# A change to a kernel

A Trainium2 kernel in raw Bass. Each change is traced through the code before it is run; then its result is given, and at the end why.

## The inputs

From the reference program:

~~~python
kernel_name = 'mk_cond_seq_d1_seqx_r4_e9ce3f'
~~~

The reference program's inputs, by name, type and shape:

~~~text
x: float32 [2, 1024, 288]
cond_1152: float32 [2, 288]
L0_cond_w_adaln: float32 [288, 1728]
L0_cond_b_adaln: float32 [1728]
L0_cond_w_qkv: float32 [288, 864]
L0_cond_b_qkv: float32 [864]
L0_cond_w_proj: float32 [288, 288]
L0_cond_b_proj: float32 [288]
L0_cond_w_gate: float32 [288, 4]
L0_cond_w1: float32 [4, 288, 1152]
L0_cond_b1: float32 [4, 1152]
L0_cond_w2: float32 [4, 1152, 288]
L0_cond_b2: float32 [4, 288]
~~~

## The kernel

This version passes the check below. Parts that the changes do not touch are left out, as marked.

~~~python
from contextlib import ExitStack
import concourse.bass as bass
from concourse import mybir
ALU = mybir.AluOpType
ACT = mybir.ActivationFunctionType
AX = mybir.AxisListType
F32 = mybir.dt.float32
F32R = mybir.dt.float32r
P = 128
B, N, C = 2, 1024, 288
T = B * N
NT = T // P
NH, HD = 16, 18
HP = 32
HA = HD + 1
GH = 4
NG = NH // GH
GG = B * NG
GC = GH * HD
HALF = N // 2
KT = N // P
QT = HALF // P
MOD = 6 * C
NE, H = 4, 1152
HT = H // P
CH = 512
NCH = T // CH
TCH = CH // P
# ... lines 29 to 32 left out
G_MSA, SH_MLP, SC_MLP, G_MLP = 0, C, 2 * C, 3 * C
PRODUCTS = [(0, 0, 0, 0), (0, 1, 0, 1), (0, 2, 0, 2), (0, 0, 1, 0), (0, 1, 1, 1), (1, 0, 0, 0), (1, 1, 0, 1)]
def f32(ap):
    return ap.bitcast(F32)
def split_weights(eng, hi, lo, raw, done):
    n = done[1]
    eng.tensor_copy(hi, raw).then_inc(done[0], 1)
    eng.wait_ge(done[0], n + 1)
    eng.tensor_tensor(lo, raw[:, 0:2], f32(hi[:, 0:2]), ALU.subtract).then_inc(done[0], 1)
    for i, q in enumerate((1, 3)):
        s = slice(q * HP, q * HP + REM)
        eng.wait_ge(done[0], n + 2 + i)
        eng.tensor_tensor(hi[s, 2], raw[s, 2], f32(hi[s, 2]), ALU.subtract).then_inc(done[0], 1)
    eng.wait_ge(done[0], n + 4)
def load_rows(eng, dst, w, sem):
    eng.dma_start(dst[:, 0:2], w[0:2 * P].rearrange("(k p) n -> p k n", p=P)).then_inc(sem, 16)
    for q in range(4):
        eng.dma_start(dst[q * HP:q * HP + REM, 2], w[2 * P:C]).then_inc(sem, 16)
LOADS = 5
def rounds(*stages, extra=None):
    for r in range(NT + max(d for d, _ in stages)):
        for d, stage in stages:
            if 0 <= r - d < NT:
                stage(r - d)
        if extra:
            extra(r)
def build_kernel(nc, x, cond, w_adaln, b_adaln, w_qkv, b_qkv, w_proj, b_proj, w_gate, w1, b1, w2, b2, out):
    outer = ExitStack()
    def sb(stack, name, shape, dt=F32):
        return stack.enter_context(nc.sbuf_tensor(name, shape, dt))
    def pb(stack, name, shape, dt=F32):
        return stack.enter_context(nc.psum_tensor(name, shape, dt))
    def sem(stack, name):
        return stack.enter_context(nc.semaphore(name))
# ... lines 67 to 70 left out
    with outer:
        x_hi = sb(outer, "x_hi", [P, 3, T], F32R)
        x_lo = sb(outer, "x_lo", [P, 2, T], F32R)
        mod_late = sb(outer, "mod_late", [P, B, 4 * C])
        ident = sb(outer, "ident", [P, P])
        half_neg = sb(outer, "half_neg", [P, NT])
        setup_and_attention = ExitStack()
        with setup_and_attention:
# ... lines 79 to 85 left out
            setup(nc, sb, pb, sem, xt, cond, w_adaln, b_adaln, w_qkv, b_qkv, x_hi, x_lo, mod_late, ident, half_neg, v_aug,
                  wqk)
            attention(nc, sb, pb, sem, w_qkv, x_hi, x_lo, ident, v_aug, wqk, o_dram)
        experts(nc, sb, pb, sem, xt, ot, o_dram, w_proj, b_proj, w_gate, w1, b1, w2, b2, x_hi, x_lo, mod_late, ident,
# ... lines 90 to 98 left out
def split_group_weights(eng, wqk, g):
    wqk_raw, wqk_hi, wqk_lo, _, w_ld, w_split, _ = wqk
    eng.wait_ge(w_ld, 16 * 6 * (g + 1))
    hi = wqk_hi[:, :, :, :, 0:HD].rearrange("p k a h d -> p (k a) h d")
    lo = wqk_lo[:, :, :, :, 0:HD].rearrange("p k a h d -> p (k a) h d")
    raw = wqk_raw[:].rearrange("p k a (h d) -> p (k a) h d", d=HD)
    eng.tensor_copy(hi, raw).then_inc(w_split, 1)
    eng.wait_ge(w_split, 4 * g + 1)
    eng.tensor_tensor(lo, raw[:, 0:4], f32(hi[:, 0:4]), ALU.subtract).then_inc(w_split, 1)
    for i, q in enumerate((1, 3)):
        r = slice(q * HP, q * HP + REM)
        eng.wait_ge(w_split, 4 * g + 2 + i)
        eng.tensor_tensor(hi[r, 4:6], raw[r, 4:6], f32(hi[r, 4:6]), ALU.subtract).then_inc(w_split, 1)
    eng.wait_ge(w_split, 4 * g + 4)
def setup(nc, sb, pb, sem, xt, cond, w_adaln, b_adaln, w_qkv, b_qkv, x_hi, x_lo, mod_late, ident, half_neg, v_aug,
          wqk):
    ctx = ExitStack()
    KC, KN = 96, 3
    wqk_raw, wqk_hi, wqk_lo, bqk, w_ld, _, bias_ld = wqk
    with ctx:
        mod_early = sb(ctx, "mod_early", [P, B, 2 * C])
        x_in = sb(ctx, "x_in", [P, NT, C])
# ... lines 121 to 129 left out
        stats = sb(ctx, "stats", [P, NT, 6])
        mv = sb(ctx, "mv", [P, NT, 2])
        veps = sb(ctx, "veps", [P, NT])
        rstd = sb(ctx, "rstd", [P, NT])
        shift = sb(ctx, "shift", [P, NT])
        xn = sb(ctx, "xn", [P, 2, C])
        xm = sb(ctx, "xm", [P, 2, C])
# ... lines 137 to 154 left out
        stat_ok = sem(ctx, "stat_ok")
        mv_ok = sem(ctx, "mv_ok")
# ... lines 157 to 159 left out
        xn_ok = sem(ctx, "xn_ok")
        xm_ok = sem(ctx, "xm_ok")
        h_ok = sem(ctx, "h_ok")
        rem_ok = sem(ctx, "rem_ok")
# ... lines 164 to 172 left out
        def _(sp):
            for b in range(B):
                sp.dma_start(cond_t[:, :, b], cond[b].rearrange("(k p) -> p k", p=KC)).then_inc(cond_ld, 16)
            for part, cols in enumerate((slice(0, EARLY), slice(EARLY, MOD))):
# ... lines 177 to 180 left out
                if part == 0:
                    for i in range(0, NT, 4):
                        sp.dma_start(x_in[:, i:i + 4], xt[:, i:i + 4]).then_inc(x_ld[i // 4], 16)
# ... lines 184 to 192 left out
        def _(pool):
            nc.gpsimd.memset(ident[:], 0.0).then_inc(const_ok, 1)
# ... lines 195 to 198 left out
            pool.wait_ge(wv_ld, 16 * LOADS)
# ... lines 200 to 204 left out
            for b in range(B):
                s = slice(b * KT, (b + 1) * KT)
                pool.wait_ge(veps_ok, b + 1)
                nc.gpsimd.tensor_tensor(rstd[:, s], veps[:, s], half_neg[:, s], ALU.pow).then_inc(rstd_ok, 1)
            def add_shift(t):
                pool.wait_ge(xm_ok, t + 1)
                if t >= 4:
                    pool.wait_ge(t_ok, t - 3)
                nc.gpsimd.tensor_tensor(h[:, t % 4, 0:C], xm[:, t % 2], mod_early[:, t // KT, SH_MSA:SH_MSA + C],
                                        ALU.add).then_inc(h_ok, 1)
# ... lines 215 to 218 left out
        def _(act):
# ... lines 220 to 224 left out
            def normalise(t):
                act.wait_ge(shift_ok, 2 * (t // KT) + 2)
                if t >= 2:
                    act.wait_ge(xm_ok, t - 1)
                nc.scalar.activation(xn[:, t % 2], x_in[:, t], ACT.Identity, scale=rstd[:, t:t + 1],
                                     bias=shift[:, t:t + 1]).then_inc(xn_ok, 1)
            def remainder(t):
                act.wait_ge(h_ok, t + 1)
                rem = h[:, t % 4, 2 * P:C].unsqueeze(1).broadcast_to([P, 3, REM])
                nc.scalar.copy(h[:, t % 4, C:3 * P].rearrange("p (q c) -> p q c", q=3), rem).then_inc(rem_ok, 1)
            def high_part(t):
                act.wait_ge(t_ok, t + 1)
                nc.scalar.copy(x_hi[:, :, t * P:(t + 1) * P], t_ps[t % 3][:]).then_inc(hi_ok, 1)
            rounds((5, high_part), (3, remainder), (0, normalise))
        @block.vector
        def _(dve):
# ... lines 241 to 243 left out
            nc.vector.tensor_scalar(sig[:], sig[:], 1.0, None, ALU.add).then_inc(silu_step, 1)
# ... lines 245 to 247 left out
            nc.vector.tensor_tensor(silu[:], cond_t[:], sig[:], ALU.mult).then_inc(silu_step, 1)
# ... lines 249 to 252 left out
            def moments(b):
                for t in range(b * KT, (b + 1) * KT):
                    dve.wait_ge(x_ld[t // 4], 16)
                    nc.vector.bn_stats(stats[:, t], x_in[:, t]).then_inc(stat_ok, 1)
                for t in range(b * KT, (b + 1) * KT):
                    dve.wait_ge(stat_ok, t + 1)
                    nc.vector.bn_aggr(mv[:, t], stats[:, t]).then_inc(mv_ok, 1)
                s = slice(b * KT, (b + 1) * KT)
                dve.wait_ge(mv_ok, (b + 1) * KT)
                nc.vector.tensor_scalar(veps[:, s], mv[:, s, 1], LN_EPS, None, ALU.add).then_inc(veps_ok, 1)
            def shifts(b):
                s = slice(b * KT, (b + 1) * KT)
                dve.wait_ge(rstd_ok, b + 1)
                nc.vector.tensor_tensor(shift[:, s], mv[:, s, 0], rstd[:, s], ALU.mult).then_inc(shift_ok, 1)
                dve.wait_ge(shift_ok, 2 * b + 1)
                nc.vector.tensor_scalar(shift[:, s], shift[:, s], -1.0, None, ALU.mult).then_inc(shift_ok, 1)
# ... lines 269 to 280 left out
            dve.wait_ge(mod_ok, 2 * B)
            dve.wait_ge(bv_ld, 16)
            def scale(t):
                dve.wait_ge(xn_ok, t + 1)
                if t >= 2:
                    dve.wait_ge(h_ok, t - 1)
                nc.vector.tensor_tensor(xm[:, t % 2], xn[:, t % 2], mod_early[:, t // KT, SC_MSA:SC_MSA + C],
                                        ALU.mult).then_inc(xm_ok, 1)
            def low_parts(t):
# ... lines 290 to 292 left out
                nc.vector.tensor_tensor(x_hi[2 * HP:P, 2, s], t_ps[t % 3][2 * HP:P, 2], f32(x_hi[2 * HP:P, 2, s]),
                                        ALU.subtract).then_inc(lo_ok, 1)
            def values(t):
                dve.wait_ge(v_mm, t + 1)
                nc.vector.tensor_tensor(v_aug[:, t, :, 0:HD], v_ps[t % 2][:, 0:C].rearrange("p (h d) -> p h d", d=HD),
                                        bv[:].rearrange("p (h d) -> p h d", d=HD), ALU.add).then_inc(v_ok, 1)
# ... lines 299 to 303 left out
        def _(pe):
            def modulation(i):
                b, j = MOD_BLOCKS[i]
                if i in (0, 2 * B):
                    pe.wait_ge(wa_ld[i // (2 * B)], 32)
                if i >= 3:
                    pe.wait_ge(mod_ok, i - 2)
                for k in range(KN):
                    rows = slice(0, KC + (k == KN - 1))
                    mm = nc.tensor.matmul(mod_ps[i % 3][:, 0:C], silu_b[rows, k, b], wa[rows, k, j * C:(j + 1) * C],
                                          start=(k == 0), stop=(k == KN - 1))
                mm.then_inc(mod_mm, 1)
# ... lines 316 to 320 left out
            def transposes(t):
                pe.wait_ge(rem_ok, t + 1)
                if t >= 3:
                    pe.wait_ge(lo_ok, t - 2)
                for k in range(3):
                    mm = nc.tensor.transpose(t_ps[t % 3][:, k], h[:, t % 4, k * P:(k + 1) * P], ident[:])
                mm.then_inc(t_ok, 1)
            def values(t):
# ... lines 329 to 331 left out
                for i, (xs, xk, ws, wk) in enumerate(PRODUCTS):
                    mm = nc.tensor.matmul(v_ps[t % 2][:, 0:C], (x_hi, x_lo)[xs][:, xk, t * P:(t + 1) * P],
                                          (wv_hi, wv_lo)[ws][:, wk], start=(i == 0), stop=(i == 6))
                mm.then_inc(v_mm, 1)
# ... lines 336 to 364 left out
def attention(nc, sb, pb, sem, w_qkv, x_hi, x_lo, ident, v_aug, wqk, o_dram):
    ctx = ExitStack()
    with ctx:
# ... lines 368 to 404 left out
        def low_part(eng, g, u):
            n = 4 * g + u
            half, a = u // 2, u % 2
            eng.wait_ge(proj_ok, n + 1)
            eng.tensor_tensor(parts[:, (Q_LO, K_LO)[a], half], proj_f[:, u % 2], f32(parts[:, (Q_HI, K_HI)[a], half]),
                              ALU.subtract).then_inc(parts_ok, 1)
# ... lines 411 to 413 left out
        def _(sp):
# ... lines 415 to 418 left out
            def load_stack(g):
# ... lines 420 to 424 left out
                for h in range(GH):
                    for q, kinds in enumerate((slice(Q_HI, K_HI + 1), slice(Q_HI, K_LO + 1, 2), slice(Q_LO, K_HI + 1, 2))):
                        sp.dma_start(f32(stack[s][q * HP:q * HP + n, h]).rearrange("p a b n -> p a (b n)"),
                                     f32(parts[h * HP:h * HP + n, kinds]).rearrange("p a b n -> p a (b n)"))\
                          .then_inc(stack_ld[h], 16)
            def load_rows_of_max(g, half):
# ... lines 431 to 435 left out
                for part, q in enumerate((0, 2)):
                    sp.dma_start(f32(stack[s][q * HP + HD:q * HP + HA, :, 0, half]),
                                 rows_dram[g, half, part].rearrange("(a h t) n -> a h (t n)", a=1, h=GH))\
                      .then_inc(rows_ld[half], 16)
            def store(g, half):
# ... lines 441 to 446 left out
            for g in range(GG):
# ... lines 448 to 452 left out
                else:
                    load_rows_of_max(g, 1)
                    store(g - 1, 1)
                if g + 1 < GG:
                    load_rows_of_max(g + 1, 0)
                store(g, 0)
                load_w(g + 3)
            store(GG - 1, 1)
# ... lines 461 to 463 left out
        def _(pool):
# ... lines 465 to 476 left out
        def _(act):
            act.sem_inc(exp_free, 2)
            act.wait_ge(bias_ld, 16 * 16)
            def project(g, u):
# ... lines 481 to 491 left out
            def out_of_bank(g, half):
                n = 2 * g + half
                act.wait_ge(pv_free, 2 + 16 * g + KT * (half + 1))
                if n >= 2:
                    act.wait_ge(out_mm, n - 1)
                nc.scalar.copy(o_sb[:, half], o_ps[:]).then_inc(o_evac, 1)
            for u in range(4):
                project(0, u)
            for g in range(GG):
                for st in range(STEPS):
                    for h in range(GH):
                        n = 64 * g + 4 * st + h
                        if h == 2:
                            if st == 0 and g >= 1:
                                out_of_bank(g - 1, 1)
                            if st == KT:
                                out_of_bank(g, 0)
                            if st >= 1:
                                for unit in plan(g)[1][st - 1]:
                                    project(*unit)
# ... lines 512 to 518 left out
        def _(dve):
# ... lines 520 to 527 left out
            def rows(g, half):
# ... lines 529 to 534 left out
                nc.vector.tensor_tensor(rows_lo[:, half], misc[0:GH * QT, 0:P], f32(rows_hi[:, half]),
                                        ALU.subtract).then_inc(rows_step, 1)
            def normalise(g, half):
                n = 2 * g + half
                o = misc[:].rearrange("p (t c) -> p t c", c=HP)
                dve.wait_ge(out_mm, n + 1)
                nc.vector.reciprocal(rsum[:, half], o[:, :, HD]).then_inc(rsum_ok, 1)
                dve.wait_ge(rsum_ok, n + 1)
                if g >= 1:
                    dve.wait_ge(out_st[half], 16 * g)
                nc.vector.tensor_tensor(o_norm[:, half], o[:, :, 0:HD],
                                        rsum[:, half].unsqueeze(2).broadcast_to([P, QT * GH, HD]),
                                        ALU.mult).then_inc(out_ok, 1)
# ... lines 548 to 552 left out
            for g in range(GG):
                for tiles, _, row_turns, out_turns in zip(*plan(g)):
# ... lines 555 to 558 left out
                    for turn in out_turns:
                        normalise(*turn)
            normalise(GG - 1, 1)
        @block.tensor
        def _(pe):
# ... lines 564 to 570 left out
            def project(g, u):
# ... lines 572 to 576 left out
                for i, (xs, xk, ws, wk) in enumerate(PRODUCTS):
                    w = (wqk_hi, wqk_lo)[ws][:, wk, a].rearrange("p h d -> p (h d)")
                    mm = nc.tensor.matmul(misc[:], w, (x_hi, x_lo)[xs][:, xk, tok:tok + HALF],
                                          start=(i == 0), stop=(i == 6))
                mm.then_inc(proj_mm, 1)
            def maximum(g, m):
# ... lines 583 to 587 left out
                for kh in range(2):
                    mm = nc.tensor.matmul(m_ps[m % 2][:, kh * HALF:(kh + 1) * HALF],
                                          stack[s][:, h, 0, half, qt * P:(qt + 1) * P], stack[s][:, h, 1, kh],
                                          start=True, stop=True)
                mm.then_inc(max_mm, 1)
            def rows(g, half):
# ... lines 594 to 596 left out
                nc.tensor.transpose(misc[0:GH * QT, 0:P], negmax[:, half, g % 2], ident[:]).then_inc(rows_mm, 1)
            def outputs(g, half):
# ... lines 599 to 601 left out
                for t in range(QT):
                    mm = nc.tensor.transpose(misc[:, t * P:(t + 1) * P], o_sb[:, half, t * P:(t + 1) * P], ident[:])
                mm.then_inc(out_mm, 1)
            def scores(g, st, heads):
                half, kt, s = st // KT, st % KT, g % 2
# ... lines 607 to 613 left out
            def values(g, st):
                half, kt = st // KT, st % KT
# ... lines 616 to 622 left out
                tile = (g // NG) * KT + kt
                for h in range(GH):
                    mm = nc.tensor.matmul(o_ps[h * HP:h * HP + HA], v_aug[:, tile, (g % NG) * GH + h],
                                          probs[:, st % 2, h], start=(kt == 0), stop=(kt == KT - 1))
                mm.then_inc(pv_free, 1)
            for u in range(4):
                project(0, u)
# ... lines 630 to 632 left out
            for g in range(GG):
                for st, (tiles, units, row_turns, out_turns) in enumerate(zip(*plan(g))):
# ... lines 635 to 650 left out
                    for unit in units:
                        project(*unit)
            values(GG - 1, STEPS - 1)
            outputs(GG - 1, 1)
def experts(nc, sb, pb, sem, xt, ot, o_dram, w_proj, b_proj, w_gate, w1, b1, w2, b2, x_hi, x_lo, mod_late, ident,
            half_neg):
    ctx = ExitStack()
    PIECE = 3 * P
    PIECES = 6
    x1_dram = nc.dram_tensor("x1_scratch", (P, NT, C), F32, kind="Internal").ap()
    with ctx:
        w1_hi = [sb(ctx, "w1_hi0", [P, 3, H], F32R)]
        w1_lo = [sb(ctx, "w1_lo0", [P, 2, H], F32R)]
        w2_hi = [sb(ctx, "w2_hi0", [P, HT, C], F32R)]
        w2_lo = [sb(ctx, "w2_lo0", [P, HT, C], F32R)]
        w_raw = sb(ctx, "w_raw", [P, 2, 3, PIECE])
        b1c = sb(ctx, "b1c", [P, NE, HT])
# ... lines 668 to 673 stand in the diff
        b2_ld = sem(ctx, "b2_ld")
        def load_piece(eng, e, i):
            n = PIECES * e + i
            buf = w_raw[:, i % 2]
            if n >= 2:
                eng.wait_ge(piece_ok, n - 1)
            if i < 3:
                c = slice(i * PIECE, (i + 1) * PIECE)
                eng.dma_start(buf[:, 0:2], w1[e, 0:2 * P, c].rearrange("(k p) n -> p k n", p=P))\
                   .then_inc(piece_ld[i % 2], 16)
                for q in range(4):
                    eng.dma_start(buf[q * HP:q * HP + REM, 2], w1[e, 2 * P:C, c]).then_inc(piece_ld[i % 2], 16)
            else:
# ... lines 687 to 724 stand in the diff
        wp_hi = sb(ctx, "wp_hi", [P, 3, C], F32R)
        wp_lo = sb(ctx, "wp_lo", [P, 2, C], F32R)
        wg_raw = sb(ctx, "wg_raw", [P, 3, NE])
# ... lines 728 to 747 stand in the diff
        top = sb(ctx, "top", [P, NT])
# ... lines 749 to 755 stand in the diff
        wp_ld = sem(ctx, "wp_ld")
        wg_ld = sem(ctx, "wg_ld")
# ... lines 758 to 763 stand in the diff
        orem_ok = sem(ctx, "orem_ok")
        to_mm = sem(ctx, "to_mm")
# ... lines 766 to 779 stand in the diff
        hi_ok = sem(ctx, "hi_ok2")
        lo_ok = sem(ctx, "lo_ok2")
# ... lines 782 to 787 stand in the diff
            def load(t):
# ... lines 789 to 795 stand in the diff
                sp.dma_start(x_in[:, t % 4], xt[:, t]).then_inc(xr_ld[t % 4], 16)
# ... lines 797 to 905 stand in the diff
                step += 1
                instruction.then_inc(gate_step, 1)
                dve.wait_ge(gate_step, step)
            dve.wait_ge(gate_mm, NT)
            then(nc.vector.tensor_copy(logits[:], gate_ps[:]))
            for e in range(NE):
                nc.vector.memset(rank[:, :, e], float(NE - 1 - e))
            pairs = [(i, j) for i in range(NE) for j in range(i + 1, NE)]
            for n, (i, j) in enumerate(pairs):
                then(nc.vector.tensor_tensor(ge[:, n], logits[:, :, i], logits[:, :, j], ALU.is_ge))
                then(nc.vector.tensor_tensor(rank[:, :, j], rank[:, :, j], ge[:, n], ALU.add))
                then(nc.vector.tensor_tensor(rank[:, :, i], rank[:, :, i], ge[:, n], ALU.subtract))
            then(nc.vector.tensor_reduce(top[:], logits[:], AX.X, ALU.max))
            then(nc.vector.tensor_tensor(shifted[:], logits[:], top[:].unsqueeze(2).broadcast_to([P, NT, NE]),
                                         ALU.subtract))
            dve.wait_ge(gexp_ok, 1)
            then(nc.vector.scalar_tensor_tensor(out=weight[:], in0=rank[:], scalar=2.0, in1=weight[:],
                                                op0=ALU.is_lt, op1=ALU.mult))
            then(nc.vector.tensor_reduce(wsum[:], weight[:], AX.X, ALU.add))
            then(nc.vector.reciprocal(wsum[:], wsum[:]))
            then(nc.vector.tensor_tensor(cw[:], weight[:], wsum[:].unsqueeze(2).broadcast_to([P, NT, NE]), ALU.mult))
        @block.tensor
# ... lines 928 to 946 stand in the diff
                pe.wait_ge(rem_ok, t + 1)
# ... lines 948 to 954 stand in the diff
                if t == 0:
                    pe.wait_ge(wg_ok, 4)
                for i, (xs, xk, ws, wk) in enumerate(PRODUCTS):
# ... lines 958 to 966 stand in the diff
    assert HT % RING == 0
    with ctx:
        hid = sb(ctx, "hid", [P, RING, CH])
        hid_hi = sb(ctx, "hid_hi", [P, RING, CH], F32R)
        hid_lo = sb(ctx, "hid_lo", [P, RING, CH], F32R)
        acc = sb(ctx, "acc", [P, NT, C])
        part = sb(ctx, "part", [P, TCH, C])
        x1 = sb(ctx, "x1_in", [P, 2, C])
        gated = sb(ctx, "gated", [P, 2, C])
        res = sb(ctx, "res", [P, 2, C])
        h_ps = [pb(ctx, f"h_ps{i}", [P, CH]) for i in range(RING)]
        y_ps = [pb(ctx, f"e_ps{i}", [P, 512]) for i in range(TCH)]
        up_mm = sem(ctx, "up_mm")
        gelu_ok = sem(ctx, "gelu_ok")
        hi_ok = sem(ctx, "hid_hi_ok")
        split_ok = sem(ctx, "split_ok")
# ... lines 983 to 990 left out
        def chunks(eng, e, body):
            if e < NE - 1:
                with eng.Fori(0, NCH) as c:
# ... lines 994 to 999 left out
        def _(sp):
            for e in range(1, NE):
                for i in range(PIECES):
                    load_piece(sp, e, i)
            for t in range(NT):
                if t >= 2:
                    sp.wait_ge(res_ok, t - 1)
                sp.dma_start(x1[:, t % 2], x1_dram[:, t]).then_inc(x1_ld[t % 2], 16)
                if t >= 1:
                    sp.wait_ge(res_ok, t)
                    sp.dma_start(ot[:, t - 1], res[:, (t - 1) % 2]).then_inc(out_st[(t - 1) % 2], 16)
            sp.wait_ge(res_ok, NT)
            sp.dma_start(ot[:, NT - 1], res[:, (NT - 1) % 2]).then_inc(out_st[(NT - 1) % 2], 16)
            for i in range(2):
                sp.wait_ge(out_st[i], 16 * NT // 2)
        @block.gpsimd
        def _(pool):
            pool.sem_inc(add_ok, TCH)
            for e in range(NE):
                for c in range(NCH):
                    if e + 1 < NE and c < 3:
# ... lines 1021 to 1027 stand in the diff
                        pool.wait_ge(bias_ok, n + 1)
                        pool.wait_ge(part_ok, TCH + n + 1)
                        nc.gpsimd.tensor_tensor(acc[:, tile], acc[:, tile], part[:, t], ALU.add).then_inc(add_ok, 1)
        @block.scalar
        def _(act):
            act.sem_inc(gelu_ok, RING)
            act.sem_inc(part_ok, TCH)
            act.wait_ge(b1_ld, 16)
            for e in range(NE):
                def chunk(c, n, e=e):
                    for ht in range(HT):
                        k = n * HT + ht
                        act.wait_ge(up_mm, k + 1)
                        act.wait_ge(split_ok, k + 1)
                        nc.scalar.activation(hid[:, ht % RING], h_ps[ht % RING][:], ACT.Gelu_apprx_tanh,
                                             bias=b1c[:, e, ht:ht + 1]).then_inc(gelu_ok, 1)
                    act.wait_ge(down_mm, RING + (n + 1) * HT)
                    for t in range(TCH):
                        act.wait_ge(add_ok, n * TCH + t + 1)
                        nc.scalar.activation(part[:, t], y_ps[t][:, 0:C], ACT.Copy,
                                             scale=cw[:, c * TCH + t, e:e + 1]).then_inc(part_ok, 1)
                chunks(act, e, chunk)
        @block.vector
        def _(dve):
            dve.sem_inc(split_ok, RING)
            dve.wait_ge(b2_ld, 16)
            def finish(tile):
                n = NT * (NE - 1) + tile
                dve.wait_ge(add_ok, TCH + n + 1)
                nc.vector.tensor_tensor(gated[:, tile % 2], acc[:, tile], mod_late[:, tile // KT, G_MLP:G_MLP + C],
                                        ALU.mult).then_inc(gated_ok, 1)
# ... lines 1059 to 1062 left out
                nc.vector.tensor_tensor(res[:, tile % 2], gated[:, tile % 2], x1[:, tile % 2], ALU.add)\
                  .then_inc(res_ok, 1)
            for e in range(NE):
                def chunk(c, n, e=e):
                    for ht in range(HT):
# ... lines 1068 to 1072 left out
                        nc.vector.tensor_tensor(hid_lo[:, ht % RING], hid[:, ht % RING], f32(hid_hi[:, ht % RING]),
                                                ALU.subtract).then_inc(split_ok, 1)
                        if 3 <= ht < 3 + TCH:
                            t = ht - 3
                            acc_t, cw_t = acc[:, c * TCH + t], cw[:, c * TCH + t, e:e + 1]
                            if e == 0:
                                nc.vector.tensor_scalar(acc_t, b2b[:, e], cw_t, None, ALU.mult).then_inc(bias_ok, 1)
                            else:
                                dve.wait_ge(add_ok, TCH + n * TCH + t + 1 - NT)
                                nc.vector.scalar_tensor_tensor(out=acc_t, in0=b2b[:, e], scalar=cw_t, in1=acc_t,
                                                               op0=ALU.mult, op1=ALU.add).then_inc(bias_ok, 1)
                        if e == NE - 1 and c >= 1 and ht in (2, 4, 6, 8):
# ... lines 1085 to 1089 left out
        def _(pe):
            pe.sem_inc(down_mm, RING)
            for e in range(NE):
                pe.wait_ge(piece_ok, PIECES * (e + 1))
                def chunk(c, n, e=e):
                    w1s, w2s = (w1_hi[e % 2], w1_lo[e % 2]), (w2_hi[e % 2], w2_lo[e % 2])
                    def up(ht):
                        k = n * HT + ht
                        pe.wait_ge(gelu_ok, k + 1)
                        for i, (xs, xk, ws, wk) in enumerate(PRODUCTS):
                            mm = nc.tensor.matmul(h_ps[ht % RING][:], w1s[ws][:, wk, ht * P:(ht + 1) * P],
                                                  (x_hi, x_lo)[xs][:, xk, bass.ds(c * CH, CH)],
                                                  start=(i == 0), stop=(i == 6))
                        mm.then_inc(up_mm, 1)
                    def down(ht):
                        k = n * HT + ht
                        pe.wait_ge(split_ok, RING + k + 1)
                        for t in range(TCH):
                            if ht == 0:
                                pe.wait_ge(part_ok, n * TCH + t + 1)
                            s = slice(t * P, (t + 1) * P)
                            for i, (hs, ws) in enumerate(((hid_hi, 0), (hid_hi, 1), (hid_lo, 0))):
                                mm = nc.tensor.matmul(y_ps[t][:, 0:C], hs[:, ht % RING, s], w2s[ws][:, ht],
                                                      start=(ht == 0 and i == 0), stop=(ht == HT - 1 and i == 2))
                        mm.then_inc(down_mm, 1)
# ... lines 1115 to 1123 left out
def kernel(**inputs):
# ... lines 1125 to 1133 left out
    out = nc.dram_tensor("out", (B, N, C), F32, kind="ExternalOutput").ap()
# ... lines 1135 to 1137 left out
~~~

## The check

Each version is built for the chip and then run in the instruction-level simulator with its race detector on. The run must end, and the outputs must be finite and agree with the reference within bounds. A version can fail by a data race, a semaphore race, a deadlock, NaN or inf, wrong values, a read of memory that it has not written, or a refusal by the build. The simulator fills memory that was never written with NaN and refuses most reads of bytes that still belong to an earlier tile.

## Change 1, to the kernel above

~~~diff
--- before.py
+++ after.py
@@ -668,6 +668,7 @@
         b2b = sb(ctx, "b2b", [P, NE, C])
         cw = sb(ctx, "cw", [P, NT, NE])
         piece_ld = [sem(ctx, f"piece_ld{i}") for i in range(2)]
+        piece_hi = sem(ctx, "piece_hi")
         piece_step = sem(ctx, "piece_step")
         piece_ok = sem(ctx, "piece_ok")
         b1_ld = sem(ctx, "b1_ld")
@@ -687,38 +688,42 @@
                 r = slice((i - 3) * PIECE, (i - 2) * PIECE)
                 eng.dma_start(buf[:, :, 0:C], w2[e, r].rearrange("(k p) n -> p k n", p=P))\
                    .then_inc(piece_ld[i % 2], 16)
-        def split_piece(pool, e, i):
-            loads = (LOADS, LOADS + LOADS, 2 * LOADS + 1) if i % 2 == 0 else (LOADS, LOADS + 1, LOADS + 2)
-            steps = 12 * e + (3 * i if i < 3 else 6 + i)
-            pool.wait_ge(piece_ld[i % 2], 16 * (loads[2] * e + loads[i // 2]))
-            raw = w_raw[:, i % 2]
+        def piece(e, i):
             if i < 3:
-                hi, lo = w1_hi[e % 2][:, :, i * PIECE:(i + 1) * PIECE], w1_lo[e % 2][:, :, i * PIECE:(i + 1) * PIECE]
-                nc.gpsimd.tensor_copy(hi, raw).then_inc(piece_step, 1)
-                pool.wait_ge(piece_step, steps + 1)
-                nc.gpsimd.tensor_tensor(lo, raw[:, 0:2], f32(hi[:, 0:2]), ALU.subtract).then_inc(piece_step, 1)
-                pool.wait_ge(piece_step, steps + 2)
-                nc.gpsimd.tensor_tensor(hi[HP:2 * HP, 2], raw[HP:2 * HP, 2], f32(hi[HP:2 * HP, 2]), ALU.subtract)\
-                  .then_inc(piece_step, 1)
-                pool.wait_ge(piece_step, steps + 3)
-                nc.gpsimd.tensor_tensor(hi[3 * HP:P, 2], raw[3 * HP:P, 2], f32(hi[3 * HP:P, 2]), ALU.subtract)\
-                  .then_inc(piece_ok, 1)
-                pool.wait_ge(piece_ok, PIECES * e + i + 1)
-            else:
-                hi, lo = (w[e % 2][:, 3 * (i - 3):3 * (i - 2)] for w in (w2_hi, w2_lo))
-                nc.gpsimd.tensor_copy(hi, raw[:, :, 0:C]).then_inc(piece_step, 1)
-                pool.wait_ge(piece_step, steps + 1)
-                nc.gpsimd.tensor_tensor(lo, raw[:, :, 0:C], f32(hi), ALU.subtract).then_inc(piece_ok, 1)
+                c = slice(i * PIECE, (i + 1) * PIECE)
+                return w_raw[:, i % 2], w1_hi[e % 2][:, :, c], w1_lo[e % 2][:, :, c]
+            r = slice(3 * (i - 3), 3 * (i - 2))
+            return w_raw[:, i % 2, :, 0:C], w2_hi[e % 2][:, r], w2_lo[e % 2][:, r]
+        def high_piece(copy, eng, e, i):
+            loads = (LOADS, 2 * LOADS, 2 * LOADS + 1) if i % 2 == 0 else (LOADS, LOADS + 1, LOADS + 2)
+            eng.wait_ge(piece_ld[i % 2], 16 * (loads[2] * e + loads[i // 2]))
+            raw, hi, _ = piece(e, i)
+            copy(hi, raw).then_inc(piece_hi, 1)
+        def low_piece(pool, e, i):
+            pool.wait_ge(piece_hi, PIECES * e + i + 1)
+            raw, hi, lo = piece(e, i)
+            if i >= 3:
+                nc.gpsimd.tensor_tensor(lo, raw, f32(hi), ALU.subtract).then_inc(piece_ok, 1)
+                return
+            steps = 6 * e + 2 * i
+            nc.gpsimd.tensor_tensor(lo, raw[:, 0:2], f32(hi[:, 0:2]), ALU.subtract).then_inc(piece_step, 1)
+            pool.wait_ge(piece_step, steps + 1)
+            nc.gpsimd.tensor_tensor(hi[HP:2 * HP, 2], raw[HP:2 * HP, 2], f32(hi[HP:2 * HP, 2]), ALU.subtract)\
+              .then_inc(piece_step, 1)
+            pool.wait_ge(piece_step, steps + 2)
+            nc.gpsimd.tensor_tensor(hi[3 * HP:P, 2], raw[3 * HP:P, 2], f32(hi[3 * HP:P, 2]), ALU.subtract)\
+              .then_inc(piece_ok, 1)
+            pool.wait_ge(piece_ok, PIECES * e + i + 1)
         between(nc, sb, pb, sem, xt, o_dram, w_proj, b_proj, w_gate, b1, b2, x_hi, x_lo, mod_late, ident, half_neg,
-                x1_dram, b1c, b2b, cw, b1_ld, b2_ld, load_piece, split_piece, PIECES)
+                x1_dram, b1c, b2b, cw, b1_ld, b2_ld, load_piece, high_piece, low_piece, PIECES)
         w1_hi.append(sb(ctx, "w1_hi1", [P, 3, H], F32R))
         w1_lo.append(sb(ctx, "w1_lo1", [P, 2, H], F32R))
         w2_hi.append(sb(ctx, "w2_hi1", [P, HT, C], F32R))
         w2_lo.append(sb(ctx, "w2_lo1", [P, HT, C], F32R))
         mixture(nc, sb, pb, sem, ot, x_hi, x_lo, mod_late, x1_dram, w1_hi, w1_lo, w2_hi, w2_lo, b1c, b2b, cw,
-                b1_ld, b2_ld, piece_ok, load_piece, split_piece, PIECES)
+                b1_ld, b2_ld, piece_ok, load_piece, high_piece, low_piece, PIECES)
 def between(nc, sb, pb, sem, xt, o_dram, w_proj, b_proj, w_gate, b1, b2, x_hi, x_lo, mod_late, ident, half_neg,
-            x1_dram, b1c, b2b, cw, b1_ld, b2_ld, load_piece, split_piece, PIECES):
+            x1_dram, b1c, b2b, cw, b1_ld, b2_ld, load_piece, high_piece, low_piece, PIECES):
     ctx = ExitStack()
     with ctx:
         wp_raw = sb(ctx, "wp_raw", [P, 3, C])
@@ -728,20 +733,20 @@
         wg_hi = sb(ctx, "wg_hi", [P, 3, NE], F32R)
         wg_lo = sb(ctx, "wg_lo", [P, 2, NE], F32R)
         bp = sb(ctx, "bp", [P, C])
+        bpg = sb(ctx, "bpg", [P, B, C])
         o_in = sb(ctx, "o_in", [P, 4, 3 * P])
         x_in = sb(ctx, "xr", [P, 4, C])
-        ot_hi = sb(ctx, "ot_hi", [P, 2, 3, P], F32R)
-        ot_lo = sb(ctx, "ot_lo", [P, 2, 2, P], F32R)
-        y = sb(ctx, "y", [P, 2, C])
+        ot_hi = sb(ctx, "ot_hi", [P, 3, 3, P], F32R)
+        ot_lo = sb(ctx, "ot_lo", [P, 3, 2, P], F32R)
+        xb = sb(ctx, "xb", [P, 4, C])
         gy = sb(ctx, "gy", [P, 2, C])
         x1 = sb(ctx, "x1", [P, 4, C])
         stats = sb(ctx, "stats2", [P, 2, 6])
         mv = sb(ctx, "mv2", [P, 4, 2])
         veps = sb(ctx, "veps2", [P, NT])
         rstd = sb(ctx, "rstd2", [P, NT])
-        xn = sb(ctx, "xn2", [P, 2, C])
-        xm = sb(ctx, "xm2", [P, 2, C])
-        h = sb(ctx, "h2", [P, 2, 3 * P])
+        xc = sb(ctx, "xc", [P, 3, C])
+        h = sb(ctx, "h2", [P, 4, 3 * P])
         logits = sb(ctx, "logits", [P, NT, NE])
         rank = sb(ctx, "rank", [P, NT, NE])
         ge = sb(ctx, "ge", [P, 6, NT])
@@ -749,7 +754,7 @@
         shifted = sb(ctx, "shifted", [P, NT, NE])
         weight = sb(ctx, "weight", [P, NT, NE])
         wsum = sb(ctx, "wsum", [P, NT])
-        to_ps = [pb(ctx, f"to_ps{i}", [P, 3, P]) for i in range(2)]
+        to_ps = [pb(ctx, f"to_ps{i}", [P, 3, P]) for i in range(3)]
         y_ps = [pb(ctx, f"y_ps{i}", [P, 512]) for i in range(2)]
         tx_ps = [pb(ctx, f"tx_ps{i}", [P, 3, P]) for i in range(2)]
         gate_ps = pb(ctx, "gate_ps", [P, NT, NE])
@@ -758,6 +763,7 @@
         bp_ld = sem(ctx, "bp_ld")
         wp_ok = sem(ctx, "wp_ok")
         wg_ok = sem(ctx, "wg_ok")
+        bpg_ok = sem(ctx, "bpg_ok")
         o_ld = [sem(ctx, f"o_ld{i}") for i in range(4)]
         xr_ld = [sem(ctx, f"xr_ld{i}") for i in range(4)]
         x1_st = [sem(ctx, f"x1_st{i}") for i in range(4)]
@@ -766,14 +772,14 @@
         ohi_ok = sem(ctx, "ohi_ok")
         olo_ok = sem(ctx, "olo_ok")
         y_mm = sem(ctx, "y_mm")
-        y_ok = sem(ctx, "y_ok")
+        xb_ok = sem(ctx, "xb_ok")
         gy_ok = sem(ctx, "gy_ok")
         x1_ok = sem(ctx, "x1_ok")
-        stat_step = sem(ctx, "stat_step2")
+        stat_ok = sem(ctx, "stat_ok2")
+        mv_ok = sem(ctx, "mv_ok2")
         veps_ok = sem(ctx, "veps_ok2")
         rstd_ok = sem(ctx, "rstd_ok2")
-        xn_ok = sem(ctx, "xn_ok2")
-        xm_ok = sem(ctx, "xm_ok2")
+        xc_ok = sem(ctx, "xc_ok")
         h_ok = sem(ctx, "h_ok2")
         rem_ok = sem(ctx, "rem_ok2")
         tx_mm = sem(ctx, "tx_mm")
@@ -782,6 +788,11 @@
         gate_mm = sem(ctx, "gate_mm")
         gate_step = sem(ctx, "gate_step")
         gexp_ok = sem(ctx, "gexp_ok")
+        def pieces(first, what):
+            def extra(r):
+                if r >= first and (r - first) % 3 == 0 and (r - first) // 3 < PIECES:
+                    what((r - first) // 3)
+            return extra
         block = ctx.enter_context(nc.Block())
         @block.sync
         def _(sp):
@@ -789,7 +800,7 @@
                 b, half, qt = t // KT, (t % KT) // QT, t % QT
                 if t >= 4:
                     sp.wait_ge(to_mm, t - 3)
-                    sp.wait_ge(x1_ok, t - 3)
+                    sp.wait_ge(xb_ok, t - 3)
                 sp.dma_start(o_in[:, t % 4, 0:C].rearrange("p (g c) -> p g c", g=NG),
                              o_dram[b * NG:(b + 1) * NG, half, :, qt * GC:(qt + 1) * GC]
                              .rearrange("g p c -> p g c")).then_inc(o_ld[t % 4], 16)
@@ -797,109 +808,107 @@
             def store(t):
                 sp.wait_ge(x1_ok, t + 1)
                 sp.dma_start(x1_dram[:, t], x1[:, t % 4]).then_inc(x1_st[t % 4], 16)
-            load_rows(sp, wp_raw, w_proj, wp_ld)
-            rounds((0, load), (4, store))
+            rounds((7, store), (0, load), extra=pieces(2, lambda i: load_piece(sp, 0, i)))
             for i in range(4):
                 sp.wait_ge(x1_st[i], 16 * (NT // 4))
         @block.gpsimd
         def _(pool):
-            pool.wait_ge(wp_ld, 16 * LOADS)
-            split_weights(pool, wp_hi[:], wp_lo[:], wp_raw[:], (wp_ok, 0))
-            pool.wait_ge(wg_ld, 16 * LOADS)
-            split_weights(pool, wg_hi[:], wg_lo[:], wg_raw[:], (wg_ok, 0))
+            for b in range(B):
+                pool.wait_ge(bp_ld, 16)
+                nc.gpsimd.tensor_tensor(bpg[:, b], bp[:], mod_late[:, b, G_MSA:G_MSA + C], ALU.mult)\
+                  .then_inc(bpg_ok, 1)
+            pool.wait_ge(bpg_ok, B)
+            def gated_bias(t):
+                pool.wait_ge(xr_ld[t % 4], 16 * (t // 4 + 1))
+                if t >= 4:
+                    pool.wait_ge(x1_ok, t - 3)
+                nc.gpsimd.tensor_tensor(xb[:, t % 4], x_in[:, t % 4], bpg[:, t // KT], ALU.add).then_inc(xb_ok, 1)
             def add_x(t):
-                pool.wait_ge(xr_ld[t % 4], 16 * (t // 4 + 1))
                 pool.wait_ge(gy_ok, t + 1)
+                pool.wait_ge(xb_ok, t + 1)
                 if t >= 4:
                     pool.wait_ge(x1_st[t % 4], 16 * (t // 4))
-                    pool.wait_ge(xn_ok, t - 3)
-                nc.gpsimd.tensor_tensor(x1[:, t % 4], x_in[:, t % 4], gy[:, t % 2], ALU.add).then_inc(x1_ok, 1)
+                    pool.wait_ge(xc_ok, t - 3)
+                nc.gpsimd.tensor_tensor(x1[:, t % 4], xb[:, t % 4], gy[:, t % 2], ALU.add).then_inc(x1_ok, 1)
             def root(t):
                 pool.wait_ge(veps_ok, t + 1)
                 nc.gpsimd.tensor_tensor(rstd[:, t:t + 1], veps[:, t:t + 1], half_neg[:, t:t + 1], ALU.pow)\
                   .then_inc(rstd_ok, 1)
-            def shift(t):
-                pool.wait_ge(xm_ok, t + 1)
-                if t >= 2:
-                    pool.wait_ge(tx_mm, t - 1)
-                nc.gpsimd.tensor_tensor(h[:, t % 2, 0:C], xm[:, t % 2], mod_late[:, t // KT, SH_MLP:SH_MLP + C],
-                                        ALU.add).then_inc(h_ok, 1)
-            rounds((1, add_x), (2, root), (3, shift))
-            for i in range(PIECES):
-                split_piece(pool, 0, i)
+            rounds((10, root), (6, add_x), (1, gated_bias), extra=pieces(5, lambda i: low_piece(pool, 0, i)))
         @block.scalar
         def _(act):
+            load_rows(act, wp_raw, w_proj, wp_ld)
             load_rows(act, wg_raw, w_gate, wg_ld)
             act.dma_start(bp[:], b_proj.rearrange("(a n) -> a n", a=1).broadcast_to([P, C])).then_inc(bp_ld, 16)
-            def remainder(src, t, buf):
+            act.dma_start(b1c[:], b1.rearrange("e (t p) -> p e t", p=P)).then_inc(b1_ld, 16)
+            act.dma_start(b2b[:], b2.rearrange("(a e) n -> a e n", a=1).broadcast_to([P, NE, C])).then_inc(b2_ld, 16)
+            def remainder(src, buf):
                 rem = src[:, buf, 2 * P:C].unsqueeze(1).broadcast_to([P, 3, REM])
                 return nc.scalar.copy(src[:, buf, C:3 * P].rearrange("p (q c) -> p q c", q=3), rem)
             def attn_remainder(t):
                 act.wait_ge(o_ld[t % 4], 16 * (t // 4 + 1))
-                if t >= 4:
-                    act.wait_ge(to_mm, t - 3)
-                remainder(o_in, t, t % 4).then_inc(orem_ok, 1)
+                remainder(o_in, t % 4).then_inc(orem_ok, 1)
             def attn_high(t):
                 act.wait_ge(to_mm, t + 1)
-                if t >= 2:
-                    act.wait_ge(y_mm, t - 1)
-                nc.scalar.copy(ot_hi[:, t % 2], to_ps[t % 2][:]).then_inc(ohi_ok, 1)
+                if t >= 3:
+                    act.wait_ge(y_mm, t - 2)
+                nc.scalar.copy(ot_hi[:, t % 3], to_ps[t % 3][:]).then_inc(ohi_ok, 1)
             def x_remainder(t):
                 act.wait_ge(h_ok, t + 1)
-                remainder(h, t, t % 2).then_inc(rem_ok, 1)
+                remainder(h, t % 4).then_inc(rem_ok, 1)
             def x_high(t):
                 act.wait_ge(tx_mm, t + 1)
                 nc.scalar.copy(x_hi[:, :, t * P:(t + 1) * P], tx_ps[t % 2][:]).then_inc(hi_ok, 1)
-            rounds((0, attn_remainder), (0, attn_high), (3, x_remainder), (4, x_high))
-            for i in range(3):
-                load_piece(act, 0, i)
-            act.dma_start(b1c[:], b1.rearrange("e (t p) -> p e t", p=P)).then_inc(b1_ld, 16)
-            act.dma_start(b2b[:], b2.rearrange("(a e) n -> a e n", a=1).broadcast_to([P, NE, C])).then_inc(b2_ld, 16)
-            for i in range(3, PIECES):
-                load_piece(act, 0, i)
+            rounds((14, x_high), (12, x_remainder), (2, attn_high), (0, attn_remainder),
+                   extra=pieces(4, lambda i: high_piece(nc.scalar.copy, act, 0, i)))
             act.wait_ge(gate_step, 1 + 18 + 2)
             nc.scalar.activation(weight[:], shifted[:], ACT.Exp).then_inc(gexp_ok, 1)
         @block.vector
         def _(dve):
+            dve.wait_ge(wp_ld, 16 * LOADS)
+            split_weights(dve, wp_hi[:], wp_lo[:], wp_raw[:], (wp_ok, 0))
+            dve.wait_ge(wg_ld, 16 * LOADS)
+            split_weights(dve, wg_hi[:], wg_lo[:], wg_raw[:], (wg_ok, 0))
             def attn_low(t):
                 dve.wait_ge(ohi_ok, t + 1)
-                nc.vector.tensor_tensor(ot_lo[:, t % 2], to_ps[t % 2][:, 0:2], f32(ot_hi[:, t % 2, 0:2]), ALU.subtract)
-                nc.vector.tensor_tensor(ot_hi[2 * HP:P, t % 2, 2], to_ps[t % 2][2 * HP:P, 2],
-                                        f32(ot_hi[2 * HP:P, t % 2, 2]), ALU.subtract).then_inc(olo_ok, 1)
-            def bias_and_gate(t):
+                nc.vector.tensor_tensor(ot_lo[:, t % 3], to_ps[t % 3][:, 0:2], f32(ot_hi[:, t % 3, 0:2]), ALU.subtract)
+                nc.vector.tensor_tensor(ot_hi[2 * HP:P, t % 3, 2], to_ps[t % 3][2 * HP:P, 2],
+                                        f32(ot_hi[2 * HP:P, t % 3, 2]), ALU.subtract).then_inc(olo_ok, 1)
+            def gate(t):
                 dve.wait_ge(y_mm, t + 1)
-                if t == 0:
-                    dve.wait_ge(bp_ld, 16)
-                nc.vector.tensor_tensor(y[:, t % 2], y_ps[t % 2][:, 0:C], bp[:], ALU.add).then_inc(y_ok, 1)
-                dve.wait_ge(y_ok, t + 1)
                 if t >= 2:
                     dve.wait_ge(x1_ok, t - 1)
-                nc.vector.tensor_tensor(gy[:, t % 2], y[:, t % 2], mod_late[:, t // KT, G_MSA:G_MSA + C],
+                nc.vector.tensor_tensor(gy[:, t % 2], y_ps[t % 2][:, 0:C], mod_late[:, t // KT, G_MSA:G_MSA + C],
                                         ALU.mult).then_inc(gy_ok, 1)
             def moments(t):
                 dve.wait_ge(x1_ok, t + 1)
-                nc.vector.bn_stats(stats[:, t % 2], x1[:, t % 4]).then_inc(stat_step, 1)
-                dve.wait_ge(stat_step, 2 * t + 1)
-                nc.vector.bn_aggr(mv[:, t % 4], stats[:, t % 2]).then_inc(stat_step, 1)
-                dve.wait_ge(stat_step, 2 * t + 2)
+                nc.vector.bn_stats(stats[:, t % 2], x1[:, t % 4]).then_inc(stat_ok, 1)
+            def mean_and_variance(t):
+                dve.wait_ge(stat_ok, t + 1)
+                nc.vector.bn_aggr(mv[:, t % 4], stats[:, t % 2]).then_inc(mv_ok, 1)
+            def variance_and_centre(t):
+                dve.wait_ge(mv_ok, t + 1)
                 nc.vector.tensor_scalar(veps[:, t:t + 1], mv[:, t % 4, 1:2], LN_EPS, None, ALU.add)\
                   .then_inc(veps_ok, 1)
-            def normalise(t):
+                nc.vector.scalar_tensor_tensor(out=xc[:, t % 3], in0=x1[:, t % 4], scalar=mv[:, t % 4, 0:1],
+                                               in1=mod_late[:, t // KT, SC_MLP:SC_MLP + C],
+                                               op0=ALU.subtract, op1=ALU.mult).then_inc(xc_ok, 1)
+            def modulate(t):
+                dve.wait_ge(xc_ok, t + 1)
                 dve.wait_ge(rstd_ok, t + 1)
-                nc.vector.tensor_scalar(xn[:, t % 2], x1[:, t % 4], mv[:, t % 4, 0:1], rstd[:, t:t + 1],
-                                        ALU.subtract, ALU.mult).then_inc(xn_ok, 1)
-                dve.wait_ge(xn_ok, t + 1)
-                if t >= 2:
-                    dve.wait_ge(h_ok, t - 1)
-                nc.vector.tensor_tensor(xm[:, t % 2], xn[:, t % 2], mod_late[:, t // KT, SC_MLP:SC_MLP + C],
-                                        ALU.mult).then_inc(xm_ok, 1)
+                if t >= 4:
+                    dve.wait_ge(tx_mm, t - 3)
+                nc.vector.scalar_tensor_tensor(out=h[:, t % 4, 0:C], in0=xc[:, t % 3], scalar=rstd[:, t:t + 1],
+                                               in1=mod_late[:, t // KT, SH_MLP:SH_MLP + C],
+                                               op0=ALU.mult, op1=ALU.add).then_inc(h_ok, 1)
             def x_low(t):
                 s = slice(t * P, (t + 1) * P)
                 dve.wait_ge(hi_ok, t + 1)
                 nc.vector.tensor_tensor(x_lo[:, :, s], tx_ps[t % 2][:, 0:2], f32(x_hi[:, 0:2, s]), ALU.subtract)
                 nc.vector.tensor_tensor(x_hi[2 * HP:P, 2, s], tx_ps[t % 2][2 * HP:P, 2], f32(x_hi[2 * HP:P, 2, s]),
                                         ALU.subtract).then_inc(lo_ok, 1)
-            rounds((0, attn_low), (1, bias_and_gate), (2, moments), (3, normalise), (4, x_low))
+            rounds((15, x_low), (11, modulate), (9, variance_and_centre), (8, mean_and_variance), (7, moments),
+                   (5, gate), (3, attn_low))
             step = 0
             def then(instruction):
                 nonlocal step
@@ -928,19 +937,19 @@
         def _(pe):
             def attn_transposes(t):
                 pe.wait_ge(orem_ok, t + 1)
-                if t >= 2:
-                    pe.wait_ge(olo_ok, t - 1)
+                if t >= 3:
+                    pe.wait_ge(olo_ok, t - 2)
                 for k in range(3):
-                    mm = nc.tensor.transpose(to_ps[t % 2][:, k], o_in[:, t % 4, k * P:(k + 1) * P], ident[:])
+                    mm = nc.tensor.transpose(to_ps[t % 3][:, k], o_in[:, t % 4, k * P:(k + 1) * P], ident[:])
                 mm.then_inc(to_mm, 1)
             def project(t):
                 pe.wait_ge(olo_ok, t + 1)
                 if t == 0:
                     pe.wait_ge(wp_ok, 4)
                 if t >= 2:
-                    pe.wait_ge(y_ok, t - 1)
+                    pe.wait_ge(gy_ok, t - 1)
                 for i, (xs, xk, ws, wk) in enumerate(PRODUCTS):
-                    mm = nc.tensor.matmul(y_ps[t % 2][:, 0:C], (ot_hi, ot_lo)[xs][:, t % 2, xk], (wp_hi, wp_lo)[ws][:, wk],
+                    mm = nc.tensor.matmul(y_ps[t % 2][:, 0:C], (ot_hi, ot_lo)[xs][:, t % 3, xk], (wp_hi, wp_lo)[ws][:, wk],
                                           start=(i == 0), stop=(i == 6))
                 mm.then_inc(y_mm, 1)
             def x_transposes(t):
@@ -948,7 +957,7 @@
                 if t >= 2:
                     pe.wait_ge(lo_ok, t - 1)
                 for k in range(3):
-                    mm = nc.tensor.transpose(tx_ps[t % 2][:, k], h[:, t % 2, k * P:(k + 1) * P], ident[:])
+                    mm = nc.tensor.transpose(tx_ps[t % 2][:, k], h[:, t % 4, k * P:(k + 1) * P], ident[:])
                 mm.then_inc(tx_mm, 1)
             def gate(t):
                 pe.wait_ge(lo_ok, t + 1)
@@ -958,9 +967,9 @@
                     mm = nc.tensor.matmul(gate_ps[:, t], (x_hi, x_lo)[xs][:, xk, t * P:(t + 1) * P],
                                           (wg_hi, wg_lo)[ws][:, wk], start=(i == 0), stop=(i == 6))
                 mm.then_inc(gate_mm, 1)
-            rounds((0, attn_transposes), (1, project), (4, x_transposes), (5, gate))
+            rounds((16, gate), (13, x_transposes), (4, project), (1, attn_transposes))
 def mixture(nc, sb, pb, sem, ot, x_hi, x_lo, mod_late, x1_dram, w1_hi, w1_lo, w2_hi, w2_lo, b1c, b2b, cw,
-            b1_ld, b2_ld, piece_ok, load_piece, split_piece, PIECES):
+            b1_ld, b2_ld, piece_ok, load_piece, high_piece, low_piece, PIECES):
     ctx = ExitStack()
     RING = 3
     LAG = 2
@@ -1021,7 +1030,8 @@
                         if c == 0 and e >= 1:
                             pool.wait_ge(down_mm, RING + HT * NCH * e)
                         for i in (2 * c, 2 * c + 1):
-                            split_piece(pool, e + 1, i)
+                            high_piece(nc.gpsimd.tensor_copy, pool, e + 1, i)
+                            low_piece(pool, e + 1, i)
                     for t in range(TCH):
                         tile = TCH * c + t
                         n = NT * e + tile
~~~

### Trace

1. Diff in order, no judgement.
 - New semaphore `piece_hi`. `split_piece` becomes `piece`, `high_piece` (the copy, on an engine passed in) and `low_piece` (Pool). `steps` becomes `6 * e + 2 * i`.
 - `between` and `mixture` signatures follow.
 - Buffers: `bpg` is new, `ot_hi`/`ot_lo` go to 3 slots, `y` becomes `xb` (4 slots), `xn`/`xm` become `xc` (3 slots), `h` goes to 4 slots, `to_ps` to 3 banks.
 - Semaphores: `bpg_ok`, `xb_ok`, `stat_ok`, `mv_ok`, `xc_ok` are new; `y_ok`, `stat_step`, `xn_ok`, `xm_ok` go.
 - `pieces(first, what)` builds an `extra` hook for `rounds`.
 - SP: stages `(7, store), (0, load)` with piece loads; `load` waits on `xb_ok`.
 - Pool: `bpg`, then `(10, root), (6, add_x), (1, gated_bias)` with low pieces.
 - ACT: constant loads moved up, stages `(14, 12, 2, 0)` with high pieces.
 - DVE: the weight splits, then stages 15, 11, 9, 8, 7, 5, 3.
 - PE: stages 16, 13, 4, 1 with slot changes.
 - `mixture` calls `high_piece` then `low_piece` on Pool.

2. Piece counts. Even `i` uses thresholds 5, 10, 11 and odd `i` uses 5, 6, 7, with per-expert totals 11 and 7. The loads are 5 each for i = 0, 1, 2 and 1 each for i = 3, 4, 5, so even gives 5+5+1 = 11 and odd 5+1+1 = 7. These match. `piece_hi` rises once per piece, and `low_piece` waits for `6e + i + 1`. `piece_step` rises twice for each i < 3, so 6 per expert: i = 2, e = 1 starts at 10 and waits for 11 and 12. Consistent.

3. Can a load overwrite a `w_raw` slot still being read? Piece n waits `piece_ok >= n - 1`, so piece n-2 has had its last low step; that step followed `piece_hi`, so the ACT copy has also finished reading. Closed by `eng.wait_ge(piece_ok, n - 1)`.

4. Piece schedule. SP loads piece i in round 2+3i, ACT copies it in round 4+3i, Pool finishes it in round 5+3i. SP's piece 2 in round 8 needs Pool's piece 0 in round 5. The hook adds no backward dependency by itself.

5. PSUM and space. `to_ps` 3, `y_ps` 2, `tx_ps` 2 and `gate_ps` 1 are eight banks; `[P, 3, P]` fp32 is 1536 bytes and fits one 2 KiB bank. The Trainium skill's page on PSUM gives eight banks per partition, so exactly full. SBUF growth: `bpg` 2304, `ot_hi` 1536, `ot_lo` 1024, `xb` over `y` 2304, `xc` for `xn`+`xm` -1152, `h` 3072: 9088 bytes. `between` stays near 160 KiB by the printed shapes, well short of 208 KiB.

6. Operands. `gated_bias`, `add_x` and `bpg` on Pool touch SBUF only. `gate` on DVE has one PSUM input, `y_ps`, and one SBUF input. The two `scalar_tensor_tensor` calls take `[P, 1]` fp32 pointer scalars from SBUF. All legal.

7. SP against the rest. `load(4)` in round 4 waits `to_mm >= 1`, which PE's `attn_transposes(0)` gives in round 1, and `xb_ok >= 1`, which Pool's `gated_bias(0)` gives in round 1. Both lie earlier. The wait removed from `attn_remainder` (`to_mm, t - 3`) is covered, since `o_ld` for tile t follows the SP wait on `to_mm`.

8. Pool's own order, run by hand with `rounds((10, root), (6, add_x), (1, gated_bias), ...)`, where a stage runs for tile r - d:
 - r = 1: `gated_bias(0)`, no slot wait.
 - r = 2, 3, 4: `gated_bias(1)`, `(2)`, `(3)`, no slot wait, filling `xb` slots 1, 2, 3.
 - r = 5: `add_x` would take tile -1 and is skipped; `gated_bias(4)` runs, then `low_piece` for piece 0.
 - r = 6: `add_x(0)`, then `gated_bias(5)`.

9. Question: what does `gated_bias(4)` wait for? It has `if t >= 4:` and `pool.wait_ge(x1_ok, t - 3)`, so `x1_ok >= 1`. The increments of `x1_ok`: `add_x` has `.then_inc(x1_ok, 1)`, and no other printed line of `between` raises it; no `sem_inc` primes it. The first increment therefore comes from `add_x(0)`, which Pool itself issues in round 6, behind the wait of round 5.

10. Could Pool pass that wait another way? The wait sits on Pool's single instruction stream; the Trainium skill's overview page says each engine has its own instruction stream and program counter, so `add_x(0)` cannot be reached while the earlier wait blocks. Distance check: `xb` has 4 slots, `gated_bias` runs 6 - 1 = 5 rounds ahead of `add_x`, and `add_x` precedes `gated_bias` inside a round. Tile t is prepared in round t+1, while the freeing of its slot by `add_x(t - 4)` stands in round t+2. The lead is one slot too long.

11. What stalls behind it. DVE can reach `gate(0)` and raise `gy_ok` to 1, and `gate(1)` to 2; `gate(2)` waits `x1_ok >= 1`. DVE's `moments(0)`, in round 7, would also wait there. SP's `store(0)` in round 7 waits `x1_ok >= 1`. Piece 0's low half is never issued, as it follows the stuck wait. Nothing outside Pool can raise `x1_ok`.

12. Same test on the other slot waits, briefly. `add_x(4)` (r = 10) needs `xc_ok >= 1` from DVE round 9 and `x1_st[0]` from SP round 7. `modulate(4)` (r = 15) needs `tx_mm >= 1` from PE round 13. `attn_high(3)` (r = 5) needs `y_mm >= 1` from PE round 4. `gate(2)` (r = 7) needs `x1_ok >= 1` from Pool round 6. `xc` slot 0 is rewritten for tile 3 on DVE in round 12, behind the wait for `mv_ok >= 4`, and `modulate(0)` read it in round 11, ahead of `mean_and_variance(3)`, which raises `mv_ok` to 4. Those all point backward; only `gated_bias` points forward.

13. Races before the stall. In the first rounds, `o_in` and `x_in` are covered by `o_ld`/`xr_ld`, `bpg` by `bpg_ok >= 2`, and the `ot_*` slots by `ohi_ok`, `olo_ok` and `y_mm`. None is open in tiles 0 to 3.

14. Weighing. The piece bookkeeping, banks, space and operands hold. The Pool wait in `gated_bias(4)` depends on a later instruction of the same queue on every schedule. The forecast is that Pool stops in round 5 and the kernel never ends.

Verdict before the run: it deadlocks (chance of passing: 3 in 100).

### Result

The version deadlocked.

~~~text
DeadlockException: Deadlock detected!
simulate(): machine quiescent with 12 timeline(s) still parked — deadlock:
  Core 0: PL waits for an instruction of its own.
  The program has branches, so an instruction said to be still to come may never run.
  Core 0: PL is stuck at I-6345 (TensorTensor, kernel.py:825): x1_ok (Sem192) is 0 and must be >= 1. PL I-6355 (TensorTensor, kernel.py:832) would add 1, but comes 5 instructions after this wait, on the same engine; 15 more instructions would add to it.
  Core 0: ACT is stuck at I-6557 (TensorCopy, kernel.py:847): o_ld3 (Sem176) is 16 and must be >= 32. SP I-6248 (DMACopy, kernel.py:804) would add 16, but comes 2 instructions after I-6245, where SP is stuck; 2 more instructions would add to it.
  Core 0: SP is stuck at I-6245 (DMACopy, kernel.py:810): x1_ok (Sem192) is 0 and must be >= 1. PL I-6355 (TensorTensor, kernel.py:832) would add
~~~

## Trying a fix

Steps 8 to 10 found it: PL's I-6345 is the `x1_ok >= 1` wait of `gated_bias(4)`, ahead of `add_x(0)`, I-6355. ACT's `o_ld3` and SP's I-6245 follow; the message is cut. Moving `gated_bias` one round later keeps four slots enough.

~~~diff
--- before.py
+++ after.py
@@ -835,5 +835,5 @@
                 nc.gpsimd.tensor_tensor(rstd[:, t:t + 1], veps[:, t:t + 1], half_neg[:, t:t + 1], ALU.pow)\
                   .then_inc(rstd_ok, 1)
-            rounds((10, root), (6, add_x), (1, gated_bias), extra=pieces(5, lambda i: low_piece(pool, 0, i)))
+            rounds((10, root), (6, add_x), (2, gated_bias), extra=pieces(5, lambda i: low_piece(pool, 0, i)))
         @block.scalar
         def _(act):
~~~

Now `gated_bias(4)` falls in round 6, after `add_x(0)` of that round, so its wait points backward. SP's `load(4)` in round 4 needs `xb_ok` from Pool round 2, still earlier, and `add_x(0)` finds its `xb` tile ready. No count, slot or byte changes. The remaining slot waits also point backward. The risk is a race or a numeric fault in the later rounds or in `mixture`, which the stalled run never reached. Chance of passing: 88 in 100.

The patched version passed the check.

The pass confirms that `(2, gated_bias)` removes Pool's wait on its own later instruction, and that no further deadlock, race or wrong value shows behind it in the simulator; the patched version was not run on a chip. The patch cures the fault and adds no wait. It gives up one round of the lead of `gated_bias` over `add_x`, five rounds down to four.

## Why change 1 failed

The rule comes from the code and the Trainium skill's overview: each engine has one instruction stream, so a wait cannot be met by an instruction issued later on that stream. Before the change `add_x` read `x_in` directly, and each wait in Pool's rounds was met by another engine or a DMA. A chip would hang as well: by the code nothing else raises `x1_ok`.

The trace in hindsight. The forecast was right. Steps 8 to 10 decided it, by running Pool's rounds by hand and counting who raises `x1_ok`; the message and the one-number repair bear them out. The SP stop at `store(0)` that step 11 predicted is the one reported. ACT stopped at the load of tile 7, past the wait of `attn_high(3)`, so that slot wait of step 12 was met. The failing run does not settle the other slot waits of step 12, the race claims of step 13 or the piece counts of step 2; the patched version, which keeps those lines, ran clean. No step that decided the case rested on left-out lines.

To carry over. When the stages of a software pipeline or their distances change on one engine, compare for each slot-reuse wait the round of the waiter for tile t with the round of the same engine's instruction that frees tile t minus the slot count, including the order inside a round.
